# A change to a kernel

A Trainium2 kernel in raw Bass. Each change is traced through the code before it is run; then its result is given, and at the end why.

## The inputs

From the reference program:

~~~python
kernel_name = 'mk_macaron_d2_jaxref_r4_6ea76e'
~~~

The reference program's inputs, by name, type and shape:

~~~text
L0_attn_x: float32 [8, 1024, 256]
L0_attn_w_qkv: float32 [256, 768]
L0_attn_w_out: float32 [256, 256]
L0_attn_b_out: float32 [256]
L0_ffn_Wr: float32 [256, 8]
L0_ffn_br: float32 [8]
L0_ffn_W_up: float32 [4, 256, 682]
L0_ffn_b_up: float32 [4, 682]
L0_ffn_W_down: float32 [8, 682, 256]
L0_ffn_b_down: float32 [8, 256]
L1_attn_ln_gamma: float32 [256]
L1_attn_ln_beta: float32 [256]
L1_attn_in_proj_w: float32 [1024, 256]
L1_attn_conv_w: float32 [512, 1, 4]
L1_attn_conv_b: float32 [512]
L1_attn_x_proj_w: float32 [96, 512]
L1_attn_dt_proj_w: float32 [512, 64]
L1_attn_dt_proj_b: float32 [512]
L1_attn_A_log: float32 [512, 16]
L1_attn_D: float32 [512]
L1_attn_out_proj_w: float32 [256, 512]
L1_ffn_W_r: float32 [256, 256]
L1_ffn_W_k: float32 [256, 256]
L1_ffn_W_v: float32 [256, 256]
L1_ffn_mu_r: float32 [256]
L1_ffn_mu_k: float32 [256]
~~~

## The kernel

This version passes the check below. Parts that the changes do not touch are left out, as marked.

~~~python
import concourse.bass as bass
from concourse import mybir
from contextlib import ExitStack
fp32 = mybir.dt.float32
bf16 = mybir.dt.bfloat16
i32 = mybir.dt.int32
ACT = mybir.ActivationFunctionType
ALU = mybir.AluOpType
AX = mybir.AxisListType
P = 128
B, L, D = 8, 1024, 256
N_TOK = B * L
# ... lines 13 to 15 left out
BANK = 512
# ... lines 17 to 23 left out
def hold(eng, sem, value, passed):
    eng.wait_ge(sem, value)
    eng.sem_inc(passed, 1)
class Link:
    def __init__(self, eng, sem):
        self.eng, self.sem, self.base, self.n = eng, sem, 0, 0
    def at(self, base):
        self.base, self.n = base, 0
# ... lines 32 to 35 left out
    def wait(self):
        self.eng.wait_ge(self.sem, self.base + self.n)
# ... lines 38 to 48 left out
    def sb(self, name, shape, dt=fp32):
        return self.ctx.enter_context(self.nc.sbuf_tensor(f"{self.stage}_{name}", shape, dt))
    def ps(self, name, shape, dt=fp32):
        return self.ctx.enter_context(self.nc.psum_tensor(f"{self.stage}_{name}", shape, dt))
    def sem(self, name):
        self.all_sems.append(self.nc.alloc_semaphore(f"{self.stage}_{name}"))
        return self.all_sems[-1]
# ... lines 56 to 59 left out
def norm_stats(dve, link, x, stats, mv, stats_ready, passed):
    for t in range(LT):
        link.inc(dve.bn_stats(stats[:, t, :], x[:, t, :]))
    hold(dve, link.sem, link.base + link.n, passed)
    for t in range(LT):
        ins = dve.bn_aggr(mv[:, t, :], stats[:, t, :])
# ... lines 66 to 71 left out
        ins = dve.tensor_scalar(xn[:, t, :], x[:, t, :], mv[:, t, 0:1], rstd[:, t:t + 1],
                                ALU.subtract, ALU.mult)
# ... lines 74 to 90 left out
def moe_router(nc, tag, x_in, x_out, xn_dram, Wr, br, consts, logit):
    with ExitStack() as ctx:
# ... lines 93 to 106 left out
        consts_loaded = a.sem("consts_loaded")
# ... lines 108 to 112 left out
        d_step, g_step, passed = a.sem("d_step"), a.sem("g_step"), a.sem("passed")
        with nc.Block() as block:
            @block.sync
            def _(sp):
                for dst, src in ((ident[:, :], consts["ident"]),
                                 (wr[:, :, :], Wr.rearrange("(h p) e -> p h e", p=P)),
                                 (brb[:, :], br.rearrange("(o e) -> o e", o=1).to_broadcast([P, E]))):
                    sp.dma_start(dst, src).then_inc(consts_loaded, 16)
# ... lines 121 to 152 left out
            def _(pe):
                pe.wait_ge(consts_loaded, 16 * 3)
# ... lines 155 to 167 left out
            def _(dve):
                link = Link(dve, d_step)
                dve.wait_ge(consts_loaded, 16 * 3)
# ... lines 171 to 185 left out
def moe_choose(nc, tag, xn_dram, st_dram, consts, logit, slots):
    with ExitStack() as ctx:
# ... lines 188 to 196 left out
        S = a.sb("S", [P, E, TILES])
# ... lines 198 to 223 left out
        consts_loaded = a.sem("consts_loaded")
# ... lines 225 to 232 left out
        with nc.Block() as block:
            @block.sync
            def _(sp):
                for dst, src in ((ident[:, :], consts["ident"]), (same16[:, :], consts["same16"]),
                                 (below16[:, :], consts["below16"]), (pcol[:, :], consts["pcol"]),
                                 (trow[:, :], consts["trow"])):
                    sp.dma_start(dst, src).then_inc(consts_loaded, 16)
# ... lines 240 to 253 left out
            def _(pe):
                pe.wait_ge(consts_loaded, 16 * 5)
# ... lines 256 to 279 left out
            def _(dve):
                link = Link(dve, d_step)
                dve.wait_ge(consts_loaded, 16 * 5)
# ... lines 283 to 342 left out
def moe_ffn(nc, tag, x_out, xn_dram, Wup, bup, Wdown, bdown, consts, slots):
    HALF, HT = 512, 4
    IT = 2 * GS
    with ExitStack() as ctx:
# ... lines 347 to 368 left out
        gate_ready, bu_ready, passed = a.sem("gate_ready"), a.sem("bu_ready"), a.sem("passed")
        with nc.Block() as block:
            @block.sync
            def _(sp):
                sp.dma_start(ident[:, :], consts["ident"]).then_inc(ident_loaded, 16)
                sp.dma_start(bu_all[:, :, :].rearrange("p g f -> p (g f)"), bup).then_inc(bu_loaded, 16)
                with sp.Fori(0, NG) as i:
                    sp.wait_ge(up_ready, i * IT * FT)
                    sp.dma_start(wup[:, :, :], Wup.rearrange("g (h p) f -> g p h f", p=P)[i]).then_inc(wup_loaded, 16)
                    for x in range(GS):
                        sp.wait_ge(down_ready, (i * IT + 2 * x) * 2)
                        for dst, src in ((wdn[:, 0:FT - 1, :], Wdown[:, 0:(FT - 1) * P, :].rearrange("e (j p) d -> e p j d", p=P)),
                                         (wdn[0:FR, FT - 1, :], Wdown[:, (FT - 1) * P:F, :]),
                                         (wdn[FR:FR + 1, FT - 1, :], bdown.rearrange("e (o d) -> e o d", o=1))):
                            sp.dma_start(dst, src[GS * i + x]).then_inc(wdn_loaded, 16)
            @block.gpsimd
            def _(pool):
                pool.memset(mid[0][:, FT - 1, :], 1.0).then_inc(ones_ready, 1)
                pool.memset(mid[1][:, FT - 1, :], 1.0).then_inc(ones_ready, 1)
                def gather(i, m, first):
                    n, x, u = i * IT + m, m // 2, m % 2
                    if m % 2 == 0:
                        if not first or x:
# ... lines 392 to 394 left out
                        hold(pool, idx_ready, GS * i + x + 1, passed)
                    if not first or m >= 2:
                        pool.wait_ge(psT_ready, DH * (n - 1))
                        hold(pool, gate_ready, n - 1, passed)
# ... lines 399 to 403 left out
                def add(n, m):
                    x, u = m // 2, m % 2
                    pool.wait_ge(y_ready, 2 * n + 2)
                    for j in range(HT):
                        k = HT * (m % 2) + j
                        hold(pool, y_added, 16 * (HT * n + j), passed)
# ... lines 410 to 412 left out
                def group(i, first=False):
                    for m in range(IT):
                        gather(i, m, first)
                        if not first or m >= 2:
                            add(i * IT + m - 2, (m - 2) % IT)
                group(0, first=True)
# ... lines 419 to 424 left out
            def _(act):
                act.wait_ge(ones_ready, 2)
                act.wait_ge(bu_loaded, 16)
                def group(i, first=False):
# ... lines 429 to 431 left out
                    for m in range(IT):
                        n, u = i * IT + m, m % 2
                        if not first or m >= 2:
# ... lines 435 to 440 left out
                group(0, first=True)
# ... lines 442 to 444 left out
            def _(dve):
# ... lines 446 to 452 left out
                def scale(n, m):
                    u = m % 2
                    dve.wait_ge(gate_ready, n + 1)
                    if isinstance(n, int) and n < 2:
# ... lines 457 to 465 left out
                def group(i, first=False, last=False):
                    for m in range(IT):
                        if not (last and m == IT - 1):
                            take(i + (m + 1) // IT, (m + 1) % IT)
                        if not first or m:
                            scale(i * IT + m - 1, (m - 1) % IT)
                take(0, 0)
                group(0, first=True)
                with dve.Fori(1, NG - 1) as i:
                    group(i)
                group(NG - 1, last=True)
                scale(NG * IT - 1, IT - 1)
            @block.tensor
            def _(pe):
                def turn(i, m):
                    n, u = i * IT + m, m % 2
                    pe.wait_ge(g_loaded[u], 16 * HT * (2 * i + m // 2 + 1))
                    for h in range(DH):
                        pe.wait_ge(gT_ready, DH * n if isinstance(n, int) and not n else DH * (n - 1) + h + 1)
# ... lines 485 to 487 left out
                def up(i, m):
# ... lines 489 to 491 left out
                    for f in range(FT):
                        r = P if f < FT - 1 else FR
                        if not (isinstance(n, int) and n == 0 and f < 3):
# ... lines 495 to 499 left out
                def down(i, m):
# ... lines 501 to 503 left out
                    for k in range(2):
                        pe.wait_ge(y_ready, 0 if isinstance(n, int) and not n else 2 * (n - 1) + k + 1)
# ... lines 506 to 512 left out
                def group(i, first=False, last=False):
                    for m in range(IT):
                        up(i, m)
                        if not (last and m == IT - 1):
                            turn(i + (m + 1) // IT, (m + 1) % IT)
                        if not first or m:
# ... lines 519 to 521 left out
                group(0, first=True)
                with pe.Fori(1, NG - 1) as i:
                    group(i)
                group(NG - 1, last=True)
                down(NG - 1, IT - 1)
NH, HD = 16, 16
GH = 4
GROUPS = B * NH // GH
HG = NH // GH
AUG = 2 * HD
PARTS = 3
QREP = (3, 2, 1)
SK = 6 * HD
def qkv(nc, tag, x_in, qs, ks, vs, Wqkv, consts):
    with ExitStack() as ctx:
# ... lines 537 to 549 left out
        va = [a.sb(f"va{u}", [P, HG, LT, GH, AUG]) for u in range(2)]
# ... lines 551 to 553 left out
        consts_loaded = a.sem("consts_loaded")
# ... lines 555 to 560 left out
        d_step, g_step, passed = a.sem("d_step"), a.sem("g_step"), a.sem("passed")
        QP = 2 * DH * 2
        with nc.Block() as block:
            @block.sync
            def _(sp):
                sp.dma_start(ident[:, :], consts["ident"]).then_inc(consts_loaded, 16)
                sp.dma_start(w[:, :, :], Wqkv.rearrange("(h p) e -> p h e", p=P)).then_inc(consts_loaded, 16)
                with sp.Fori(0, B // 2) as i:
                    for u in range(2):
                        sp.wait_ge(xn_ready, 2 * i)
                        sp.dma_start(xt[u][:, :, :], rows(x_in, 2 * i + u)).then_inc(x_loaded[u], 16)
                        for c in range(QP):
                            n = (2 * i + u) * QP + c
                            sp.wait_ge(part3, n + 1)
                            src = (qs, ks)[c // 4].rearrange("b k (h p) t -> b h k p t", p=P)
                            for k in range(PARTS):
                                dst = src[2 * i + u][(c // 2) % 2][k]
                                sp.dma_start(dst[:, (c % 2) * BANK:(c % 2 + 1) * BANK],
                                             part[c % 4][k][:, :]).then_inc(part_stored[c % 4], 16)
                        sp.wait_ge(v_copied, (2 * i + u) * 4 + 4)
                        sp.dma_start(vs.rearrange("b g p r -> b p g r")[2 * i + u],
# ... lines 582 to 607 left out
            def _(pool):
# ... lines 609 to 612 left out
                with pool.Fori(0, B // 2) as i:
                    for u in range(2):
                        b = 2 * i + u
                        link.at(b + 3)
                        hold(pool, stats_ready, b + 1, passed)
# ... lines 618 to 623 left out
            def _(pe):
                pe.wait_ge(consts_loaded, 32)
# ... lines 626 to 648 left out
            def _(dve):
                link = Link(dve, d_step)
                dve.wait_ge(g_step, 3)
                with dve.Fori(0, B // 2) as i:
                    for u in range(2):
# ... lines 654 to 656 left out
                        norm_stats(dve, link, xt[u], stats[u], mv[u], stats_ready, passed)
# ... lines 658 to 664 left out
                            dve.tensor_tensor(rest[c % 4][:, :], psQ[c % 4][:, :], part[c % 4][0][:, :],
                                              ALU.subtract).then_inc(rest1, 1)
                        dve.wait_ge(v_stored[u], 16 * i)
                        for c in range(LT // 2):
                            dve.wait_ge(v_ready, 4 * b + c + 1)
                            for g in range(HG):
                                ins = dve.tensor_copy(
# ... lines 672 to 684 stand in the diff
        NW = 8
        wt = [a.sb(f"wt{k}", [P, BANK]) for k in range(NW)]
        mx = a.sb("mx", [P, GH * LT])
        mrest = a.sb("mrest", [P, GH * LT])
# ... lines 689 to 694 stand in the diff
        psE = [a.ps(f"psE{k}", [P, BANK]) for k in range(2)]
        psO = a.ps("psO", [P, L])
        consts_loaded, ones_ready = a.sem("consts_loaded"), a.sem("ones_ready")
        loaded = a.sems("loaded", HG)
        m_ready, m_used = a.sem("m_ready"), a.sem("m_used")
# ... lines 700 to 705 stand in the diff
        NU = len(UNITS)
        NE = NU * GH
        TILES_M = [(x, j) for j in reversed(range(LT)) for x in range(GH)]
        total_e, total_m = sum(q1 - q0 for _, q0, q1 in UNITS), sum(j + 1 for _, j in TILES_M)
        plan, done, k = [], 0, 0
# ... lines 711 to 725 stand in the diff
                for h in range(1, HG + 1):
# ... lines 727 to 740 stand in the diff
                    row = 0
                    for p, rep in enumerate(QREP):
                        for r in range(rep):
                            for dst, src, which in ((qst, qs, p), (kst, ks, r)):
                                v = src[:, which, heads, :].rearrange("b (x d) t -> b d x t", d=HD)[b]
                                sp.dma_start(dst[hg][row:row + HD, :, :], v).then_inc(loaded[hg], 16)
                            row += HD
                    sp.dma_start(va[hg][:, :, :, :].rearrange("p t h a -> p (t h a)"), vs[:, hg][b]).then_inc(loaded[hg], 16)
                def maxima(g, hg):
                    sp.wait_ge(m_used, base(g))
                    n = GH * LT
                    for p in range(PARTS):
                        sp.dma_start(qst[hg][SK + p:SK + p + 1, :, :].rearrange("o x (j t) -> o (x j) t", t=P),
# ... lines 754 to 760 stand in the diff
                def step(g, b, hg, first=False, last=False):
                    if not isinstance(g, int) or g + HG - 1 < GROUPS:
                        if not first:
                            hold(sp, w_used, NU * g, passed)
                        load(b + (hg + HG - 1) // HG, (hg + HG - 1) % HG)
                    if not last:
                        maxima(g + 1, (hg + 1) % HG)
                    if not first:
                        store(g - 1, b if hg else b - 1, (hg - 1) % HG)
                for hg in range(HG - 1):
                    load(0, hg)
                maxima(0, 0)
                all_steps(sp, step)
                store(GROUPS - 1, B - 1, HG - 1)
                for u in range(2):
# ... lines 776 to 786 stand in the diff
                    for hg in range(HG):
                        output(HG * b + hg, b, hg)
                for hg in range(HG):
                    output(HG * (B - 1) + hg, B - 1, hg)
            @block.scalar
# ... lines 792 to 798 stand in the diff
                        k = NU * g + n
                        if not first or n >= 2:
                            act.wait_ge(w_used, k - 1)
                        for x in range(GH):
                            act.wait_ge(e_ready, k * GH + x + 1)
                            act.activation(wt[(n * GH + x) % NW][:, 0:q1 - q0], psE[x % 2][:, 0:q1 - q0], ACT.Exp,
                                           scale=HD ** -0.5).then_inc(w_ready, 1)
                        if n == 0 and not first:
                            copy_o(g - 1, (hg - 1) % HG)
                all_steps(act, step)
                copy_o(GROUPS - 1, HG - 1)
            @block.vector
            def _(dve):
                link = Link(dve, d_step)
                def maximum(start, parity, n, k):
                    x, j = TILES_M[k]
                    dve.wait_ge(m_ready, start + n + 1)
                    dve.tensor_reduce(mx[:, x * LT + j:x * LT + j + 1], psM[(parity + n) % 2][:, 0:(j + 1) * P],
                                      AX.X, ALU.max).then_inc(m_used, 1)
                def parts(start, parity, n, g):
                    link.at(3 * g)
                    dve.wait_ge(m_used, start + n)
                    link.step(dve.tensor_scalar(mp[:, 0, :], mx[:, :], -1.0, None, ALU.mult))
                    link.step(dve.scalar_tensor_tensor(mrest[:, :], mx[:, :], -1.0, mp[:, 0, :], ALU.mult, ALU.subtract))
                    link.step(dve.tensor_copy(mp[:, 1, :], mrest[:, :]))
                    dve.tensor_tensor(mp[:, 2, :], mrest[:, :], mp[:, 1, :], ALU.subtract).then_inc(mp_ready, 1)
# ... lines 825 to 850 stand in the diff
                    x, j = TILES_M[k]
                    ps = psM[(parity + n) % 2]
                    if not isinstance(start, int) or start + n >= 2:
                        pe.wait_ge(m_used, start + n - 1)
                    for c in range(0, (j + 1) * P, BANK):
                        r = min(BANK, (j + 1) * P - c)
                        diag = c + r == (j + 1) * P
                        ins = pe.matmul(ps[:, c:c + r], qst[hg][0:SK, x, j * P:(j + 1) * P], kst[hg][0:SK, x, c:c + r],
                                        start=True, stop=not diag)
                        if diag:
                            ins = pe.matmul(ps[:, c + r - P:c + r], identb[:, :], later_k[:, :], start=False, stop=True)
                    ins.then_inc(m_ready, 1)
                def parts(start, parity, n, g):
                    pe.wait_ge(mp_ready, g + 1)
# ... lines 865 to 877 stand in the diff
                        if not first or n or x >= 2:
                            pe.wait_ge(w_ready, (NU * g + n) * GH + x - 1)
                        diag = q0 == kt * P
                        ins = pe.matmul(psE[x % 2][:, 0:q1 - q0], kst[hg][0:SK + PARTS, x, kt * P:(kt + 1) * P],
                                        qst[hg][0:SK + PARTS, x, q0:q1], start=True, stop=not diag)
                        if diag:
                            ins = pe.matmul(psE[x % 2][:, 0:P], identb[:, :], later_q[:, :], start=False, stop=True)
                        ins.then_inc(e_ready, 1)
                def values(g, hg, n):
                    kt, q0, q1 = UNITS[n]
                    pe.wait_ge(w_ready, (NU * g + n + 1) * GH)
                    for x in range(GH):
                        ins = pe.matmul(psO[AUG * x:AUG * (x + 1), q0:q1], va[hg][:, kt, x, :],
                                        wt[(n * GH + x) % NW][:, 0:q1 - q0], start=(kt == 0),
# ... lines 892 to 898 stand in the diff
                    for n in range(NU):
# ... lines 900 to 917 stand in the diff
                    maximum(0, 0, k, k, 0)
# ... lines 919 to 925 stand in the diff
        w = a.sb("w", [P, DH, D])
        bb = a.sb("bb", [P, D])
        xt = [a.sb(f"xt{u}", [P, LT, D]) for u in range(2)]
        o = [a.sb(f"o{u}", [P, DH, L]) for u in range(2)]
        y = [a.sb(f"y{u}", [P, LT, D]) for u in range(2)]
        ps = [a.ps(f"ps{k}", [P, 2, D]) for k in range(4)]
        consts_loaded = a.sem("consts_loaded")
        x_loaded, o_loaded, y_stored = a.sems("x_loaded"), a.sems("o_loaded"), a.sems("y_stored")
        ps_ready, xb_ready, y_ready = a.sem("ps_ready"), a.sem("xb_ready"), a.sem("y_ready")
        with nc.Block() as block:
            @block.sync
            def _(sp):
                sp.dma_start(w[:, :, :], Wout.rearrange("(h p) e -> p h e", p=P)).then_inc(consts_loaded, 16)
                sp.dma_start(bb[:, :], bout.rearrange("(o e) -> o e", o=1).to_broadcast([P, D])).then_inc(consts_loaded, 16)
                with sp.Fori(0, B // 2) as i:
                    for u in range(2):
                        sp.wait_ge(y_ready, 4 * 2 * i)
                        sp.dma_start(xt[u][:, :, :], rows(x_in, 2 * i + u)).then_inc(x_loaded[u], 16)
                        sp.dma_start(o[u][:, :, :], oT.rearrange("b (h p) t -> b p h t", p=P)[2 * i + u]).then_inc(o_loaded[u], 16)
# ... lines 945 to 953 left out
            def _(pool):
                pool.wait_ge(consts_loaded, 32)
                with pool.Fori(0, B // 2) as i:
                    for u in range(2):
                        pool.wait_ge(x_loaded[u], 16 * i + 16)
                        pool.wait_ge(y_stored[u], 16 * i)
                        pool.tensor_tensor(y[u][:, :, :], xt[u][:, :, :],
                                           bb[:, :].rearrange("p (o d) -> p o d", o=1).to_broadcast([P, LT, D]),
                                           ALU.add).then_inc(xb_ready, 1)
            @block.tensor
            def _(pe):
                pe.wait_ge(consts_loaded, 32)
# ... lines 966 to 985 left out
def channel_mix(nc, tag, x_in, x_out, WrT, WkT, WvT, mu, consts):
    with ExitStack() as ctx:
# ... lines 988 to 1000 left out
        before = a.sb("before", [P, 2, DH, L])
# ... lines 1002 to 1011 left out
        consts_loaded = a.sem("consts_loaded")
# ... lines 1013 to 1019 left out
        d_step, g_step, passed = a.sem("d_step"), a.sem("g_step"), a.sem("passed")
# ... lines 1021 to 1026 left out
        with nc.Block() as block:
            @block.sync
            def _(sp):
                for dst, src in ((ident[:, :], consts["ident"]), (mus[:, :, :].rearrange("p a h -> p (a h)"), mu),
                                 *((d_[:, :, :], s_.rearrange("(h p) d -> p h d", p=P))
                                   for d_, s_ in ((wr, WrT), (wk, WkT), (wv, WvT)))):
                    sp.dma_start(dst, src).then_inc(consts_loaded, 16)
                for u in range(2):
                    sp.dma_start(xt[u][:, :, :], rows(x_in, u)).then_inc(x_loaded[u], 16)
                with sp.Fori(1, B // 2) as i:
                    for u in range(2):
                        hold(sp, xo_ready, 4 * (2 * i + u - 1), passed)
                        sp.dma_start(xt[u][:, :, :], rows(x_in, 2 * i + u)).then_inc(x_loaded[u], 16)
            @block.gpsimd
            def _(pool):
# ... lines 1042 to 1044 left out
                def rstds(b):
                    link.at(b + 2)
                    hold(pool, stats_ready, b + 1, passed)
                    norm_rstd(pool, link, mv, veps, rstd, neg_half, EPS, rstd_ready)
                def step(b, u, i, last):
                    if not last:
# ... lines 1051 to 1065 left out
            def _(act):
# ... lines 1067 to 1080 left out
                def step(b, u, i, last):
# ... lines 1082 to 1089 left out
                    if not last:
# ... lines 1091 to 1098 left out
            def _(dve):
                link = Link(dve, d_step)
                dve.wait_ge(consts_loaded, 16 * 5)
                dve.tensor_scalar(omu[:, :, :], mus[:, :, :], -1.0, 1.0, ALU.mult, ALU.add).then_inc(omu_ready, 1)
                def normed(b, u, i):
                    link.at(b * LT)
                    dve.wait_ge(x_loaded[u], 16 * i + 16)
                    norm_stats(dve, link, xt[u], stats, mv, stats_ready, passed)
# ... lines 1107 to 1110 left out
                def mixed(b, u):
                    dve.wait_ge(r_ready, 0 if isinstance(b, int) and not b else 4 * b - 4)
# ... lines 1113 to 1117 left out
                def step(b, u, i, last):
                    if not last:
# ... lines 1120 to 1131 left out
            def _(pe):
                pe.wait_ge(consts_loaded, 16 * 5)
# ... lines 1134 to 1136 left out
                def by_row(c, ps, src, w, used, b, ready):
# ... lines 1138 to 1141 left out
                    for j in range(2):
                        t = 2 * c + j
                        for h in range(DH):
                            ins = pe.matmul(ps[c % 2][:, j * D:(j + 1) * D], src[:, h, t * P:(t + 1) * P],
                                            w[:, h, :], start=(h == 0), stop=(h == DH - 1))
                    ins.then_inc(ready, 1)
                def step(b, u, i, last):
# ... lines 1149 to 1158 left out
                    if not last:
# ... lines 1160 to 1174 left out
def mamba_inputs(nc, tag, x_in, x_res, stk, brep, crep, ucd, zsd, w, consts):
    with ExitStack() as ctx:
# ... lines 1177 to 1216 left out
        sems = {n: a.sem(n) for n in (
            "consts_loaded", "stats_ready", "rstd_ready", "xn_ready", "xm_ready", "stats2_ready", "rstd2_ready",
            "xr_ready", "xr_stored", "p_ready", "ub_ready", "c0_ready", "cv_ready", "uc_ready", "uc_stored",
            "xd_ready", "rep_ready", "ab_ready", "ex_ready", "ln_ready", "pos_ready", "dl_ready",
            "du_ready", "part1", "rest1", "part2", "part3", "d_step", "g_step", "passed", "a_step")}
        S = sems
# ... lines 1223 to 1229 left out
        with nc.Block() as block:
            @block.sync
            def _(sp):
                for dst, src in ((ident[:, :], consts["ident"]), (pick_b[:, :], consts["pick_b"]),
                                 (pick_c[:, :], consts["pick_c"]), (vec[:, :], w["vec"]),
# ... lines 1235 to 1237 left out
                    sp.dma_start(dst, src).then_inc(S["consts_loaded"], 16)
                for u in range(2):
                    sp.dma_start(xt[u][:, :, :], rows(x_in, u)).then_inc(x_loaded[u], 16)
                def step(b, i, u, more):
                    hold(sp, S["xr_ready"], b + 1, S["passed"])
# ... lines 1243 to 1245 left out
                    for j in range(IT_):
                        hold(sp, zs_ready, IT_ * b + j + 1, S["passed"])
                        sp.dma_start(zsd[b][j * P:(j + 1) * P, :], zs[j % 2][:, :]).then_inc(zs_stored[j % 2], 16)
                    hold(sp, S["uc_ready"], IT_ * (b + 1), S["passed"])
                    sp.dma_start(ucd.rearrange("b (j p) t -> b p j t", p=P)[b], uc[:, :, :]).then_inc(S["uc_stored"], 16)
                    for k, dst in enumerate((brep, crep)):
                        hold(sp, S["rep_ready"], 2 * b + k + 1, S["passed"])
                        sp.dma_start(dst[b], rep[k][:, :]).then_inc(rep_stored[k], 16)
                    for j in range(IT_):
                        for q in range(2):
                            hold(sp, S["part3"], 2 * (IT_ * b + j) + q + 1, S["passed"])
# ... lines 1257 to 1306 left out
            def _(act):
                act.wait_ge(S["consts_loaded"], 16 * 7)
# ... lines 1309 to 1359 left out
            def _(dve):
                link = Link(dve, S["d_step"])
                dve.wait_ge(S["consts_loaded"], 16 * 7)
                def norms(b, i, u):
                    link.at(b * 2 * LT)
                    dve.wait_ge(x_loaded[u], 16 * i + 16)
                    norm_stats(dve, link, xt[u], stats, mv, S["stats_ready"], S["passed"])
# ... lines 1367 to 1371 left out
                    norm_stats(dve, link, xn, stats, mv2, S["stats2_ready"], S["passed"])
# ... lines 1373 to 1416 left out
            def _(pe):
                pe.wait_ge(S["consts_loaded"], 16 * 7)
# ... lines 1419 to 1462 left out
def mamba_scan(nc, tag, stk, brep, crep, yd, w_alog, consts):
    with ExitStack() as ctx:
# ... lines 1465 to 1482 left out
        consts_loaded, psY_zeroed = a.sem("consts_loaded"), a.sem("psY_zeroed")
# ... lines 1484 to 1486 left out
        y_ready, ys_ready, passed = a.sem("y_ready"), a.sem("ys_ready"), a.sem("passed")
# ... lines 1488 to 1498 left out
        with nc.Block() as block:
            @block.sync
            def _(sp):
                sp.dma_start(spread[:, :, :].rearrange("k r p -> k (r p)"), consts["spread"]).then_inc(consts_loaded, 16)
                sp.dma_start(gather_d[:, :], consts["gather_d"]).then_inc(consts_loaded, 16)
                sp.dma_start(alog[:, :], w_alog).then_inc(consts_loaded, 16)
                def store(m, v):
                    hold(sp, ys_ready, m + 1, passed)
                    for r in range(SG):
                        sp.dma_start(yd[m][r], ys[v][32 * r:32 * r + GD, :]).then_inc(ys_stored[v], 16)
                with sp.Fori(0, B // 2) as i:
                    for u in range(2):
                        b = 2 * i + u
                        hold(sp, hc_ready, NGRP * 2 * i + HC, passed)
                        sp.dma_start(br[u][:, :], brep[b]).then_inc(bc_loaded[u], 16)
                        sp.dma_start(cr[u][:, :], crep[b]).then_inc(bc_loaded[u], 16)
                        with sp.Fori(0, NSTK // 2) as jj:
                            for v in range(2):
                                m = NSTK * b + 2 * jj + v
                                hold(sp, u_ready, SG * (m - 1) + U, passed)
# ... lines 1519 to 1527 left out
            def _(act):
                link = Link(act, a_step)
                act.sem_inc(dA_ready, D_A)
                for v in range(2):
                    act.sem_inc(ys_stored[v], 1)
                act.wait_ge(consts_loaded, 48)
# ... lines 1534 to 1553 left out
            def _(pe):
                pe.sem_inc(u_ready, U)
                pe.sem_inc(y_ready, Y)
                pe.wait_ge(consts_loaded, 48)
                pe.wait_ge(psY_zeroed, 1)
                def sums(m, v):
                    pe.wait_ge(hc_ready, SG * m + HC)
                    pe.wait_ge(ys_ready, m + 1)
                    for c in range(0, L, BANK):
                        for r in range(SG):
                            ins = pe.matmul(psY[32 * r:32 * r + GD, c:c + BANK], gather_d[:, :],
                                            hc[SG * v + r][:, c:c + BANK], start=True, stop=True)
                    ins.then_inc(y_ready, 1)
                def step(m, b, u, i, jj, v):
                    pe.wait_ge(st_loaded[v], 16 * PARTS * ((NSTK // 2) * b + jj + 1))
                    for r in range(SG):
# ... lines 1570 to 1578 left out
                        if r == 2:
                            sums(m, 1 - v)
                stacks(pe, step)
                sums(B * NSTK, 1)
            @block.vector
            def _(dve):
                dve.sem_inc(dB_ready, D_B)
                dve.sem_inc(hs_ready, HS)
# ... lines 1587 to 1609 left out
def mamba_output(nc, tag, x_res, x_out, yd, ucd, zsd, w_outT, d_vec):
    with ExitStack() as ctx:
# ... lines 1612 to 1620 left out
        consts_loaded = a.sem("consts_loaded")
        in_loaded, x_loaded, x_stored = a.sems("in_loaded"), a.sems("x_loaded"), a.sems("x_stored")
        skip_ready, gated_ready, ps_ready, x_ready = (a.sem(n) for n in ("skip_ready", "gated_ready", "ps_ready", "x_ready"))
        passed = a.sem("passed")
        with nc.Block() as block:
            @block.sync
            def _(sp):
                sp.dma_start(w[:, :, :], w_outT.rearrange("(h p) e -> p h e", p=P)).then_inc(consts_loaded, 16)
                sp.dma_start(dv[:, :], d_vec).then_inc(consts_loaded, 16)
                def load(b, u):
                    for dst, src in ((y, channels), (uc, ucd), (zs, zsd)):
                        sp.dma_start(dst[u][:, :, :], src.rearrange("b (j p) t -> b p j t", p=P)[b]).then_inc(in_loaded[u], 16)
# ... lines 1633 to 1635 left out
                with sp.Fori(1, B // 2) as i:
                    for u in range(2):
                        hold(sp, x_stored[u], 16 * i, passed)
                        load(2 * i + u, u)
            @block.scalar
            def _(act):
                with act.Fori(0, B // 2) as i:
                    for u in range(2):
                        hold(act, x_ready, 4 * (2 * i + u) + 4, passed)
# ... lines 1645 to 1655 left out
            def _(pe):
                pe.wait_ge(consts_loaded, 32)
# ... lines 1658 to 1670 left out
            def _(dve):
                dve.wait_ge(consts_loaded, 32)
# ... lines 1673 to 1677 left out
                def sums(b, i, u):
                    dve.wait_ge(x_loaded[u], 16 * i + 16)
                    for k in range(LT // 2):
                        dve.wait_ge(ps_ready, 4 * b + k + 1)
                        dve.tensor_tensor(xt[u][:, 2 * k:2 * k + 2, :], xt[u][:, 2 * k:2 * k + 2, :], ps[k][:, :, :],
                                          ALU.add).then_inc(x_ready, 1)
                skips(0, 0, 0)
                with dve.Fori(0, B // 2 - 1) as i:
                    for u in range(2):
                        skips(2 * i + u + 1, i + u, 1 - u)
                        sums(2 * i + u, i, u)
                skips(B - 1, B // 2 - 1, 1)
                sums(B - 2, B // 2 - 1, 0)
                sums(B - 1, B // 2 - 1, 1)
def constants():
    import numpy as np
    p, r = np.arange(P), np.arange(XR)
    same = (p[:, None] // 16 == p[None, :] // 16)
    col = np.arange(512)
    s, c = col // (E * 16), col % 16
    return {
        "ident": np.eye(P, dtype=np.float32),
        "same16": same.astype(np.float32),
        "below16": (same & (p[:, None] < p[None, :])).astype(np.float32),
# ... lines 1702 to 1708 stand in the diff
        "gather_d": (p[:, None] // NS == p[None, :GD]).astype(np.float32),
        "pcol": p[:, None].astype(np.float32),
        "trow": np.broadcast_to((4 * c + s).astype(np.dtype("bfloat16")), (P, 512)).copy(),
    }
def laid_out(inputs):
    import numpy as np
    w = {k: np.asarray(v) for k, v in inputs.items()}
# ... lines 1716 to 1719 left out
    bu = np.zeros((NG, FT * P), np.float32)
# ... lines 1721 to 1725 left out
    out["mu"] = np.stack([w["L1_ffn_mu_r"].reshape(DH, P), w["L1_ffn_mu_k"].reshape(DH, P)]).transpose(2, 0, 1).reshape(P, 2 * DH)
# ... lines 1727 to 1729 left out
    w_dt = np.zeros((XR, DI), np.float32)
# ... lines 1731 to 1735 left out
    out["vec"] = np.concatenate([tiles(m["ln_gamma"]), tiles(m["ln_beta"]), taps, tiles(m["conv_b"]), tiles(m["dt_proj_b"])], 1)
    out["d_vec"] = tiles(m["D"])
    out["alog"] = m["A_log"].reshape(NGRP, P).T
    return {k: np.ascontiguousarray(v) for k, v in out.items()}
def build(nc, x, out, w, c):
    def dram(name, shape, dt=fp32):
        return nc.dram_tensor(name, shape, dt).ap()
    x1, x2, x3, x4, x5, res = (dram(n, [N_TOK, D]) for n in ("x1", "x2", "x3", "x4", "x5", "res"))
    table = dram("table", [N_TOK, ROW])
# ... lines 1745 to 1751 stand in the diff
    yd = dram("yd", [B * NSTK + 2, SG, GD, L])
    experts = [w[n] for n in ("Wr", "br", "W_up", "b_up", "W_down", "b_down")]
# ... lines 1754 to 1760 stand in the diff
    mamba_inputs(nc, "s1", x4, res, stk, brep, crep, ucd, zsd, w, c)
    mamba_scan(nc, "s2", stk, brep, crep, yd, w["alog"], c)
    mamba_output(nc, "s3", res, x5, yd, ucd, zsd, w["w_mout"], w["d_vec"])
    channel_mix(nc, "c2", x5, out, *mixing, c)
def kernel(**inputs):
    import numpy as np
    import concourse.bacc as bacc
# ... lines 1768 to 1770 left out
    def given(name, a):
        arrays[name] = np.ascontiguousarray(a)
# ... lines 1773 to 1779 left out
~~~

## The check

Each version is built for the chip and then run in the instruction-level simulator with its race detector on. The run must end, and the outputs must be finite and agree with the reference within bounds. A version can fail by a data race, a semaphore race, a deadlock, NaN or inf, wrong values, a read of memory that it has not written, or a refusal by the build. The simulator fills memory that was never written with NaN and refuses most reads of bytes that still belong to an earlier tile. The race detector takes semaphore waits and drains, with what follows from them, as order. Queue order serves between TensorE's matmuls and transposes, except in the row-tile case below; on another engine it does not order a compute instruction's write after an earlier compute instruction's read, whatever the distance. It also counts as data races, when nothing orders them, two engines on one PSUM bank and 32-partition quadrant, reads included; two matmuls from different row tiles of one tiling mode into one bank and quadrant; and two Pool instructions in which different Q7 cores both read or both write the same 16 partitions, the cores being counted from each operand's start partition. A wait on an engine's compute instruction covers its earlier compute instructions. Most reads of SBUF or PSUM bytes last written under another tensor's name are refused, padding included.

## Change 1, to the kernel above

~~~diff
--- before.py
+++ after.py
@@ -672,13 +672,12 @@
                                     va[u][:, g, 2 * c:2 * c + 2, :, 0:HD],
                                     psV[c % 2][:, :].rearrange("p (j g h d) -> p g j h d", j=2, g=HG, d=HD)[:, g])
                             ins.then_inc(v_copied, 1)
-def attention(nc, tag, qs, ks, vs, oT, consts):
+def attention(nc, tag, qs, ks, vs, oT, inv_dram, consts):
     with ExitStack() as ctx:
         a = Pool_(nc, ctx, tag)
         identb = a.sb("identb", [P, P], bf16)
         later_k = a.sb("later_k", [P, P], bf16)
         later_q = a.sb("later_q", [P, P], bf16)
-        pick = a.sb("pick", [P, P])
         qst = [a.sb(f"qst{u}", [P, GH, L], bf16) for u in range(HG)]
         kst = [a.sb(f"kst{u}", [P, GH, L], bf16) for u in range(HG)]
         va = [a.sb(f"va{u}", [P, LT, GH, AUG]) for u in range(HG)]
@@ -689,6 +688,9 @@
         mp = a.sb("mp", [P, PARTS, GH * LT], bf16)
         mT = a.sb("mT", [PARTS * GH * LT, P], bf16)
         oS = [a.sb(f"oS{u}", [P, L]) for u in range(2)]
+        SB = GH * L // P
+        sums = a.sb("sums", [P, SB])
+        inv = a.sb("inv", [P, SB])
         rd = a.sb("rd", [P, L])
         on = [a.sb(f"on{u}", [P, L]) for u in range(2)]
         psM = [a.ps(f"psM{k}", [P, 2 * BANK]) for k in range(2)]
@@ -700,6 +702,7 @@
         mp_ready, m_loaded = a.sem("mp_ready"), a.sem("m_loaded")
         e_ready, w_ready, w_used = a.sem("e_ready"), a.sem("w_ready"), a.sem("w_used")
         o_copied = a.sem("o_copied")
+        sums_moved, inv_ready, inv_stored, rd_loaded = (a.sem(n) for n in ("sums_moved", "inv_ready", "inv_stored", "rd_loaded"))
         on_ready, o_stored = a.sem("on_ready"), a.sems("o_stored")
         d_step, passed = a.sem("d_step"), a.sem("passed")
         UNITS = [(kt, max(q, kt * P), q + BANK) for kt in range(LT) for q in range(0, L, BANK) if q + BANK > kt * P]
@@ -711,15 +714,15 @@
         for kt, q0, q1 in UNITS:
             done += q1 - q0
             n = []
-            while k < len(TILES_M) and sum(j + 1 for _, j in TILES_M[:k + 1]) <= 1.12 * total_m * done / total_e:
+            while k < len(TILES_M) and sum(j + 1 for _, j in TILES_M[:k + 1]) <= 1.4 * total_m * done / total_e:
                 n.append(k)
                 k += 1
             plan.append(n)
-        plan[-1] += list(range(k, len(TILES_M)))
         N_M = len(TILES_M)
-        SUM_AT = len(plan[0])
+        PARTS_AT = 1 + max(n for n in range(NU) if plan[n])
+        ON = 2
         def base(g):
-            return N_M + 1 if isinstance(g, int) and g == 0 else N_M + (N_M + 2) * g
+            return (N_M + 1) * (g + 1)
         def all_steps(eng, step):
             step(0, 0, 0, first=True)
             with eng.Fori(0, B - 1) as b:
@@ -727,14 +730,10 @@
                     step(HG * b + h, b + h // HG, h % HG)
             for h in range(1, HG):
                 step(HG * (B - 1) + h, B - 1, h, last=(h == HG - 1))
-        def sums_used(g):
-            if isinstance(g, int) and g >= GROUPS - 2:
-                return base(GROUPS - 1) + (g - (GROUPS - 2)) + 1
-            return N_M + (N_M + 2) * (g + 1) + SUM_AT + 1
         with nc.Block() as block:
             @block.sync
             def _(sp):
-                for dst, src in ((identb, "identb"), (later_k, "later_k"), (later_q, "later_q"), (pick, "pick")):
+                for dst, src in ((identb, "identb"), (later_k, "later_k"), (later_q, "later_q")):
                     sp.dma_start(dst[:, :], consts[src]).then_inc(consts_loaded, 16)
                 def load(b, hg):
                     heads = slice(hg * GH * HD, (hg + 1) * GH * HD)
@@ -754,7 +753,7 @@
                                      mT[p * n:(p + 1) * n, :]).then_inc(m_loaded, 16)
                 def store(g, b, hg):
                     u = hg % 2
-                    hold(sp, on_ready, g + 1, passed)
+                    hold(sp, on_ready, g + 1 + ON, passed)
                     for x in range(GH):
                         sp.dma_start(oT[b][(hg * GH + x) * HD:(hg * GH + x + 1) * HD, :],
                                      on[u][AUG * x:AUG * x + HD, :]).then_inc(o_stored[u], 16)
@@ -776,11 +775,22 @@
                     sp.wait_ge(o_stored[u], 16 * GH * GROUPS // 2)
             @block.gpsimd
             def _(pool):
+                pool.sem_inc(on_ready, ON)
                 for u in range(HG):
                     pool.memset(kst[u][SK:SK + 32, :, :], 1.0).then_inc(ones_ready, 1)
                 def output(g, b, hg):
                     u = hg % 2
-                    pool.wait_ge(m_used, sums_used(g))
+                    hold(pool, on_ready, g + ON, passed)
+                    hold(pool, o_copied, g + 1, passed)
+                    for x in range(GH):
+                        pool.dma_start(sums[AUG * x:AUG * (x + 1), :],
+                                       oS[u][AUG * x + HD:AUG * x + HD + 1, :].rearrange("o (q t) -> o q t", t=SB)).then_inc(sums_moved, 16)
+                    hold(pool, inv_ready, g + 1, passed)
+                    pool.dma_start(inv_dram.rearrange("x (q t) -> (x q) t", t=SB), inv[:, :]).then_inc(inv_stored, 16)
+                    hold(pool, inv_stored, 16 * (g + 1), passed)
+                    for x in range(GH):
+                        pool.dma_start(rd[AUG * x:AUG * (x + 1), :], inv_dram[x:x + 1, :].to_broadcast([AUG, L])).then_inc(rd_loaded, 16)
+                    pool.wait_ge(rd_loaded, 16 * GH * (g + 1))
                     pool.wait_ge(o_stored[u], 16 * GH * (2 * b + hg // 2))
                     pool.tensor_tensor(on[u][:, :], oS[u][:, :], rd[:, :], ALU.mult).then_inc(on_ready, 1)
                 with pool.Fori(0, B - 1) as b:
@@ -792,7 +802,7 @@
             def _(act):
                 def copy_o(g, hg):
                     act.wait_ge(w_used, NU * (g + 1))
-                    act.wait_ge(on_ready, g if hg == 0 else g - 1)
+                    act.wait_ge(on_ready, g - 1 + ON)
                     act.copy(oS[hg % 2][:, :], psO[:, :]).then_inc(o_copied, 1)
                 def step(g, b, hg, first=False, last=False):
                     for n, (kt, q0, q1) in enumerate(UNITS):
@@ -825,26 +835,24 @@
                     dve.wait_ge(m_ready, start + n + 1)
                     dve.wait_ge(m_loaded, 16 * PARTS * g)
                     dve.tensor_copy(mT[:, :], psM[(parity + n) % 2][0:PARTS * GH * LT, 0:P]).then_inc(m_used, 1)
-                def sums(start, parity, n, g):
-                    dve.wait_ge(m_ready, start + n + 1)
-                    dve.wait_ge(on_ready, g)
-                    dve.reciprocal(rd[:, :], psM[(parity + n) % 2][:, :]).then_inc(m_used, 1)
+                def reciprocals(g):
+                    dve.wait_ge(sums_moved, 16 * GH * (g + 1))
+                    dve.reciprocal(inv[:, :], sums[:, :]).then_inc(inv_ready, 1)
                 def step(g, b, hg, first=False, last=False):
-                    start, parity, n = base(g), int(first), 0
+                    start, parity, n = base(g), (hg + 1) % 2, 0
                     for u in range(NU):
-                        if u == 1 and not first:
-                            sums(start, parity, n, g - 1)
-                            n += 1
                         for k in [] if last else plan[u]:
                             maximum(start, parity, n, k)
                             n += 1
-                    if not last:
-                        parts(start, parity, n, g + 1)
+                        if u == PARTS_AT and not last:
+                            parts(start, parity, n, g + 1)
+                        if u == PARTS_AT and not first:
+                            reciprocals(g - 1)
                 for k in range(N_M):
                     maximum(0, 0, k, k)
                 parts(0, 0, N_M, 0)
                 all_steps(dve, step)
-                sums(base(GROUPS - 1), 0, 1, GROUPS - 1)
+                reciprocals(GROUPS - 1)
             @block.tensor
             def _(pe):
                 def maximum(start, parity, n, k, hg):
@@ -865,13 +873,6 @@
                     pe.wait_ge(m_used, start + n - 1)
                     pe.matmul(psM[(parity + n) % 2][0:PARTS * GH * LT, 0:P], mp[:, :, :].rearrange("p k n -> p (k n)"),
                               identb[:, :], start=True, stop=True).then_inc(m_ready, 1)
-                def sums(start, parity, n, g, hg):
-                    pe.wait_ge(o_copied, g + 1)
-                    pe.wait_ge(m_used, start + n - 1)
-                    for c in range(0, L, BANK):
-                        ins = pe.matmul(psM[(parity + n) % 2][:, c:c + BANK], pick[:, :], oS[hg % 2][:, c:c + BANK],
-                                        start=True, stop=True)
-                    ins.then_inc(m_ready, 1)
                 def scores(g, hg, n, first):
                     kt, q0, q1 = UNITS[n]
                     for x in range(GH):
@@ -892,7 +893,7 @@
                                         stop=(kt == q1 // P - 1))
                     ins.then_inc(w_used, 1)
                 def step(g, b, hg, first=False, last=False):
-                    start, parity, m = base(g), int(first), 0
+                    start, parity, m = base(g), (hg + 1) % 2, 0
                     pe.wait_ge(m_loaded, 16 * PARTS * (g + 1))
                     if not last:
                         pe.wait_ge(loaded[(hg + 1) % HG], LOADS * (b + (hg + 1) // HG + 1))
@@ -900,18 +901,15 @@
                         scores(g, hg, n, first)
                         if n == 0 and not first:
                             values(g - 1, (hg - 1) % HG, NU - 1)
-                        if n == 1 and not first:
-                            sums(start, parity, m, g - 1, (hg - 1) % HG)
-                            m += 1
                         if n:
                             values(g, hg, n - 1)
                         for k in [] if last else plan[n]:
                             maximum(start, parity, m, k, (hg + 1) % HG)
                             m += 1
-                    if not last:
-                        parts(start, parity, m, g + 1)
+                        if n == PARTS_AT and not last:
+                            parts(start, parity, m, g + 1)
                 LOADS = 16 * (2 * sum(QREP) + 1)
-                pe.wait_ge(consts_loaded, 16 * 4)
+                pe.wait_ge(consts_loaded, 16 * 3)
                 pe.wait_ge(ones_ready, HG)
                 pe.wait_ge(loaded[0], LOADS)
                 for k in range(N_M):
@@ -919,7 +917,6 @@
                 parts(0, 0, N_M, 0)
                 all_steps(pe, step)
                 values(GROUPS - 1, HG - 1, NU - 1)
-                sums(base(GROUPS - 1), 0, 1, GROUPS - 1, HG - 1)
 def project_out(nc, tag, x_in, x_out, oT, Wout, bout):
     with ExitStack() as ctx:
         a = Pool_(nc, ctx, tag)
@@ -1702,7 +1699,6 @@
         "identb": np.eye(P).astype(np.dtype("bfloat16")),
         "later_k": np.where(p[None, :] > p[:, None], -4e10, 0).astype(np.dtype("bfloat16")),
         "later_q": np.where(p[:, None] > p[None, :], -4e10, 0).astype(np.dtype("bfloat16")),
-        "pick": ((p[:, None] // AUG == p[None, :] // AUG) & (p[:, None] % AUG == HD)).astype(np.float32),
         "pick_b": (r[:, None] == DTR + p[None, :] % NS).astype(np.float32),
         "pick_c": (r[:, None] == DTR + NS + p[None, :] % NS).astype(np.float32),
         "spread": np.concatenate([(r[:, None] % SD == GD * k + p[None, :] // NS) for k in range(SG)], 1).astype(np.dtype("bfloat16")),
@@ -1745,7 +1741,7 @@
     scores = dram("scores", [P, 512])
     qs, ks = dram("qs", [B, PARTS, D, L], bf16), dram("ks", [B, PARTS, D, L], bf16)
     vs = dram("vs", [B, HG, P, LT * GH * AUG])
-    oT = dram("oT", [B, D, L])
+    oT, inv = dram("oT", [B, D, L]), dram("inv", [GH, L])
     stk = dram("stk", [B, PARTS, DI, 2, L], bf16)
     brep, crep = dram("brep", [B, P, L]), dram("crep", [B, P, L])
     ucd, zsd = (dram(n, [B, DI, L]) for n in ("ucd", "zsd"))
@@ -1754,7 +1750,7 @@
     mixing = [w[n] for n in ("W_r", "W_k", "W_v", "mu")]
     moe(nc, "m1", x, x1, table, scores, *experts, c)
     qkv(nc, "a1", x1, qs, ks, vs, w["w_qkv"], c)
-    attention(nc, "a2", qs, ks, vs, oT, c)
+    attention(nc, "a2", qs, ks, vs, oT, inv, c)
     project_out(nc, "a3", x1, x2, oT, w["w_out"], w["b_out"])
     moe(nc, "m2", x2, x3, table, scores, *experts, c)
     channel_mix(nc, "c1", x3, x4, *mixing, c)
~~~

### Trace

1. The hunks, in order.
- Signature: `attention` gains `inv_dram`; SBUF `pick` is removed.
- Buffers: `SB = GH * L // P` = 32; `sums` and `inv` are new, [128, 32] fp32.
- Semaphores: `sums_moved`, `inv_ready`, `inv_stored`, `rd_loaded` are new.
- Plan: the factor goes 1.12 → 1.4; the remainder line goes; `PARTS_AT` and `ON = 2` are new; `base(g) = 33(g+1)`.
- `sums_used`, Pool's wait count, goes; SP: three constant loads remain; `store` holds on `on_ready ≥ g+1+ON`.
- Pool: `sem_inc(on_ready, ON)`; `output` gains DMAs `oS` → `sums`, `inv` → `inv_dram`, `inv_dram` → `rd`.
- ACT: `copy_o` waits on `on_ready ≥ g-1+ON`.
- DVE: `sums` becomes `reciprocals`; parity is `(hg+1)%2`; `parts` moves to unit `PARTS_AT`.
- PE: `sums` goes; same parity and `parts` move; `consts_loaded` 64 → 48.
- Host: constant `pick` goes; DRAM `inv` is [4, 1024] fp32.

2. Does the plan still place all 32 maxima? Line 13's `LT` is left out; `total_m` and L/P give LT = 8. `UNITS` has 12 entries of widths 512, 512, 384, 512, 256, 512, 128, 512, 512, 384, 256, 128, so total_e = 4608. total_m = 4·36 = 144. The threshold is 201.6·done/4608: 22.4, 44.8, 61.6, 84, 95.2, 117.6, 123.2, 145.6. Cumulative tile weights: 32 after j=7, 60, 84, 104, 120, 132, 140, 144. At unit 7, 145.6 ≥ 144, so every tile is placed, with margin 1.6. Rounding at the tie of 84 only moves a tile, identically on PE and DVE. `PARTS_AT` = 8 < NU = 12, so `parts` is reached with n = m = 32.

3. Do `m_ready` and `m_used` agree with the new `base`? The prologue makes 32 maxima plus one `parts`: 33 = base(0). Each non-last step adds 33, so step g starts at 33(g+1). SP `maxima(g)` waits `m_used ≥ base(g)`, the count right after the `mT` copy of group g: 33 for g=0, 66 for g=1, 1056 for g=31. The final total is 33 + 31·33 = 1056. It agrees.

4. Does parity keep `psM` alternating? The global index is start+n, and 33(g+1) ≡ g+1 ≡ hg+1 mod 2, since g = 4b+hg. In the loop, h = 4 gives hg = 0 and g = 4b+4: parity 1, start odd. The prologue's `parts` is index 32, slot 0; step 0 begins at index 33, slot 1. PE waits `m_used ≥ start+n-1`, which means index start+n-2, the last user of the same slot, is read. This closes.

5. Does moving `parts` earlier expose `mp`, `mx` or `mT`? The `mT` copy keeps `dve.wait_ge(m_loaded, 16 * PARTS * g)`. SP issues `maxima(g)` once `m_used ≥ base(g)`, with no wait on later DVE work. `mp` of group g+1 is written after `m_ready` waits for later PE maxima, which follow PE's `parts` matmul. `mx` is overwritten after DVE waits `m_ready` for the `parts` matmul, which waited `mp_ready`. `qst[hg+1]` rows SK..SK+2 are written while PE reads only `qst[hg]` and, earlier, rows 0:SK. Their earlier readers are scores of group g-3, covered by `m_ready` then `m_used`. No gap here.

6. The `on_ready` counts. After the initial +2, the value is 2 + products finished.
- Pool `output(g)`: `≥ g+2`, product g-1 done, so `rd` is free. For g=0 it needs 2, given by Pool's own increment.
- ACT `copy_o(g)`: `≥ g+1`, product g-2 done, the last reader of `oS[g%2]`. For g=0 it waits 1, passed by the single +2; for g=1 it waits 2; for g=31, 32.
- SP `store(g)`: `≥ g+3`, product g done; g=31 needs 34, the final value.
Is the wait for 1 ambiguous? Only one increment can cross it, because the first product follows Pool's own hold on 2. All later increments come from one engine in sequence, so each value has one source.

7. `sums`. The DMA reads row 32x+16 of `oS[u]`, 1024 elements as 32×32, into partitions 32x..32x+31; four DMAs fill all 128 partitions. The read follows `hold(pool, o_copied, g + 1, passed)`. The overwrite for group g must follow `reciprocals(g-1)`: Pool held `inv_ready ≥ g` in `output(g-1)`. The next write of `oS[u]`, `copy_o(g+2)`, follows product g, which follows `inv_ready ≥ g+1`, which follows `sums_moved ≥ 64(g+1)`. The four DMAs share a semaphore, and DVE waits for the full count; the next four are issued only after that wait. Ordered.

8. Is the source pattern legal? `oS[u][r:r+1, :].rearrange("o (q t) -> o q t")` keeps the partition in dim 0 and steps 32 elements inside the row. The Trainium skill, "DMA: Bandwidth & Descriptors", forbids later dims that step whole partitions; these do not. The passing `maxima` DMA is the mirror form on the SP queue, and dtypes match, fp32 to fp32. Row 16 of each 32-block is what `pick` selected (`p % AUG == HD`), written by the full `act.copy` of `psO`.

9. `inv` and `inv_dram`. DVE writes `inv` for group g after `sums_moved ≥ 64(g+1)`; those DMAs were issued after Pool held `inv_stored ≥ 16g` in `output(g-1)`, so the earlier read of `inv` is complete. The store to `inv_dram` follows `pool.wait_ge(rd_loaded, 16 * GH * g)` of the previous group and the holds after it. The reload follows `hold(pool, inv_stored, 16 * (g + 1), passed)`, the completion wait that the same skill page asks for. Layout: partition 32x+q, column t maps to `inv_dram[x, 32q+t]`, the reciprocal for token 32q+t of head x. The broadcast fills `rd[32x:32x+32]`; a repeating source is allowed, and the values equal those of the `pick` matmul.

10. The product. It follows `rd_loaded ≥ 64(g+1)` and the unchanged `o_stored` wait. All three operands start at partition 0, so each Q7 core keeps its own 16 partitions.

11. Can the new chain deadlock? DVE `reciprocals(g-1)` at unit 8 of step g needs `sums_moved` for g-1. That needs `copy_o(g-1)`, which needs `w_used ≥ 12g` (PE at unit 0 of step g) and product g-3, and it needs product g-2. Product g-2 needs `reciprocals(g-2)`, done in step g-1, and `o_stored` of `store(g-4)`, issued in SP step g-3. SP `store(g-1)` in step g holds until product g-1; of SP, PE step g+1 needs only `maxima(g+1)`, issued before it, and `load` for group g+2, issued in SP step g-1. PE step g+2 needs `maxima(g+2)`, behind `store(g-1)`, which depends only on step g. Last step: DVE runs `reciprocals(30)`, then `reciprocals(31)` at 2048 = 64·32. No cycle.

12. Waits lost with the removed blocks. PE `sums` held `pe.wait_ge(o_copied, g + 1)` at n == 1, directly before `values(g, hg, 0)`, which rewrites `psO` with `start=True`. What orders that matmul after `act.copy(oS, psO)` of group g-1 now? ACT issues `copy_o(g-1)` after unit 0's four activations. `values(g, hg, 0)` waits `w_ready ≥ (12g+1)·4`, unit 0's activations only, which precede the copy. But at n == 1 `scores(g, hg, 1)` runs first; x waits `w_ready ≥ (12g+1)·4 + x - 1`. For x=2 that is 48g+5, the first activation of unit 1; for x=3, the second. ACT issued those after the copy, and a wait on an engine's compute instruction covers its earlier compute instructions. So `values(g, hg, 0)` follows the copy. DVE's lost `on_ready` wait guarded `rd`, now guarded in step 6. `consts_loaded` = 48 matches three loads.

13. Weighing. Counts, parity and layouts agree, and no cycle appears. The riskiest access is the `psO` overwrite in `values(g, hg, 0)`, closed by `pe.wait_ge(w_ready, (NU * g + n) * GH + x - 1)` at n=1, x=2. A smaller risk is a refusal of the Pool-queue DMA shapes. The forecast is a pass.

Verdict before the run: it passes the check (chance of passing: 77 in 100).

### Result

The version passed the check.

## Why change 1 passed

A near version failed with a data race:

~~~text
RaceCondition: Single-core race (core 0)
WRITE(a2_rd) without proper synchronization with prior op READ(a2_rd) which is Pool instruction #260, but this WRITE is only synchronized with Pool instructions through #250. The current op is SDMA packets on SWDGE queue 0 (qPoolDynamic) engines 0,1,2,3,4,5,6,7,8,9,10,11,12,13,14,15 (#142 on engine 0).
Prior Instruction I-4688 :  PL TensorTensor wait:S[a2_o_stored0]>=R[Pool_tmp_4685] out=[dt.float32@a2_on0_set:[[1024, 128], [1, 1024]]] in=[dt.float32@a2_oS0_set:[[1024, 128], [1, 1024]], dt.float32@a2_rd_set:[[1024, 128], [1, 1024]]] op=AluOpType.mult  update:S[a2_on_ready]++1
[cut]
~~~

From that version to this one:

~~~diff
--- before.py
+++ after.py
@@ -721,4 +721,5 @@
         N_M = len(TILES_M)
         PARTS_AT = 1 + max(n for n in range(NU) if plan[n])
+        ON = 2
         def base(g):
             return (N_M + 1) * (g + 1)
@@ -753,5 +754,5 @@
                 def store(g, b, hg):
                     u = hg % 2
-                    hold(sp, on_ready, g + 1, passed)
+                    hold(sp, on_ready, g + 1 + ON, passed)
                     for x in range(GH):
                         sp.dma_start(oT[b][(hg * GH + x) * HD:(hg * GH + x + 1) * HD, :],
@@ -775,8 +776,10 @@
             @block.gpsimd
             def _(pool):
+                pool.sem_inc(on_ready, ON)
                 for u in range(HG):
                     pool.memset(kst[u][SK:SK + 32, :, :], 1.0).then_inc(ones_ready, 1)
                 def output(g, b, hg):
                     u = hg % 2
+                    hold(pool, on_ready, g + ON, passed)
                     hold(pool, o_copied, g + 1, passed)
                     for x in range(GH):
@@ -800,5 +803,5 @@
                 def copy_o(g, hg):
                     act.wait_ge(w_used, NU * (g + 1))
-                    act.wait_ge(on_ready, g if hg == 0 else g - 1)
+                    act.wait_ge(on_ready, g - 1 + ON)
                     act.copy(oS[hg % 2][:, :], psO[:, :]).then_inc(o_copied, 1)
                 def step(g, b, hg, first=False, last=False):
~~~

The weakest place is `rd`. In the passing kernel DVE wrote it behind `dve.wait_ge(on_ready, g)`. The change removes that block, and Pool-queue DMAs from `inv_dram` now write `rd`.

The guard is `hold(pool, on_ready, g + ON, passed)`. After `pool.sem_inc(on_ready, ON)` the semaphore counts 2 plus finished products, so g+2 means product g-1 has finished reading `rd`.

The near version lacked that hold. Its message names the pair: a DMA write of `a2_rd` on SWDGE queue 0, against the read by I-4688, the product `tensor_tensor(on[u], oS[u], rd)`. That read is Pool #260, and the write was synchronized only through #250.

The remaining holds do not reach that read. `o_copied ≥ g+1` carried ACT's wait `g if hg == 0 else g - 1`, which covers only product g-2 when hg ≠ 0. The message does not say which instruction #250 is. ACT's new `g - 1 + ON` also covers only g-2, so the Pool hold is the sole guard.

The deciding rule is the check's, that semaphore waits and drains, with what follows from them, give order, and the message bears it out: queue order does not order the write of a DMA that an engine issues after that engine's earlier compute instruction's read. The Trainium skill, "GPSIMD Engine Reference", agrees that completion gates only what waits on the instruction's semaphore. Behaviour on the chip: not run.

The trace in hindsight, recounted.

Step 6 decided it: "`≥ g+2`, product g-1 done, so `rd` is free". Step 12 tied that to DVE's removed wait and closed the `psO` overwrite with `w_ready ≥ 48g+5`. Step 13 ranked `psO` riskiest, while the near version's failure points to `rd`.

The pass settles, for the build and simulator, the doubt about the Pool-queue DMA shapes and ACT's wait for 1 at g=0.

Step 2 inferred LT = 8 from L/P, since the line of `LT` is left out; `total_m` is itself computed from `LT` and is no evidence for it. Step 8 took the sum row from `pick` and leaned partly on the passing `maxima` DMA.

To carry over. When a buffer's writer moves from another engine to a DMA issued on the queue of the engine that reads it, check that a wait, direct or indirect, or an explicit drain first orders the issuing engine after the previous reader's completion. Follow each indirect wait to the exact trip that it covers.
